# A change to a kernel

A Trainium2 kernel in raw Bass. Each change is traced through the code before it is run; then its result is given, and at the end why.

## The inputs

The reference program's inputs, by name, type and shape:

~~~text
x: float32 [64, 128, 128]
adj: float32 [64, 128, 128]
nodemask: float32 [64, 128]
L0_gnn_W: float32 [128, 128]
L0_gnn_a: float32 [4, 64]
L1_gnn_eps: float32 [1]
L1_gnn_W1: float32 [128, 256]
L1_gnn_b1: float32 [256]
L1_gnn_W2: float32 [256, 128]
L1_gnn_b2: float32 [128]
L2_gnn_weight: float32 [128, 128]
L2_gnn_bias: float32 [128]
L3_gnn_weight: float32 [5, 128, 128]
L3_gnn_w_ih: float32 [384, 128]
L3_gnn_w_hh: float32 [384, 128]
L3_gnn_b_ih: float32 [384]
L3_gnn_b_hh: float32 [384]
~~~

## The kernel

This version passes the check below. Parts that the changes do not touch are left out, as marked.

~~~python
from contextlib import ExitStack
import concourse.bass as bass
from concourse import mybir
from concourse.alu_op_type import AluOpType as ALU
ACT = mybir.ActivationFunctionType
AXIS = mybir.AxisListType
F32 = mybir.dt.float32
F16 = mybir.dt.float16
BF16 = mybir.dt.bfloat16
I32 = mybir.dt.int32
GRAPHS, NODES, DIM = 64, 128, 128
HEADS = 4
HEAD_DIM = DIM // HEADS
HIDDEN = 256
GRU_STEPS = 5
GATES = 3
GROUP = 4
GROUPS = GRAPHS // GROUP
COLS = GROUP * NODES
STREAMS = 2
PAIRS = GROUPS // STREAMS
BANKS = 4
SLOTS = STREAMS * GRU_STEPS
LOOP_FROM = 2
EPS = 1e-5
SLOPE = 0.2
MASKED = -(2.0 ** 120)
LO_ROW = 32
SCALE_EXP = 12
SCORE_EXP = 7
LEAST = 2.0 ** -60
def mm(nc, out, lhsT, rhs, start=True, stop=True):
    return nc.tensor.matmul(out, lhsT, rhs, start=start, stop=stop)
def build(nc, io):
    with ExitStack() as ctx:
        def sb(name, shape, dt=F32):
            return ctx.enter_context(nc.sbuf_tensor(name, shape, dt))
        t = {}
        t["x"] = sb("x_all", [128, GRAPHS, DIM])
        t["edges"] = sb("edges", [128, GRAPHS, NODES], F16)
        t["h0T"] = sb("h0T", [128, GRAPHS, NODES])
        t["ident"] = sb("ident", [128, 128])
        t["ident16"] = sb("ident16", [128, 128], F16)
# ... lines 44 to 55 left out
        t["gru_w"] = sb("gru_w", [128, 2, GRU_STEPS + 1, GATES * DIM], F16)
        t["gates_b"] = sb("gates_b", [128, 9])
        t["mask"] = sb("mask", [128, GRAPHS])
        psum = ctx.enter_context(nc.psum_tensor("psum", [128, STREAMS, BANKS, 512], F32))
        prologue(nc, io, t, psum)
        first_layers(nc, io, t, psum)
        gru_layer(nc, io, t, psum)
B_R, B_Z, B_NZ, B_IN, B_HN, UNSCALE, N_UNSCALE, SCALE, E_UNSCALE = range(9)
def prologue(nc, io, t, psum):
    with ExitStack() as ctx:
        def sb(name, shape, dt=F32):
            return ctx.enter_context(nc.sbuf_tensor(name, shape, dt))
        def sem(name):
            return ctx.enter_context(nc.semaphore(name))
# ... lines 70 to 89 left out
        turned = sem("weights_transposed")
# ... lines 91 to 96 left out
        P = psum[:, :, :, :].rearrange("p s b c -> p (s b) c")
# ... lines 98 to 119 left out
        @block.sync
        def _(sp):
            for out, in_ in loads:
                sp.dma_start(out, in_).then_inc(loaded, 16)
            with nc.allow_non_contiguous_dma(reason="bias vectors of 256 or 384 numbers, one per partition"):
                for out, in_ in columns:
                    sp.dma_start(out, in_).then_inc(loaded, 16)
        @block.gpsimd
        def _(pool):
            for k, eye in enumerate((t["ident"], t["ident16"], t["identb"])):
                pool.memset(eye[:, :], 0.0).then_inc(glink, 1)
                pool.wait_ge(glink, k + 1)
                pool.affine_select(out=eye[:, :], in_=eye[:, :], compare_op=ALU.not_equal, fill=1.0, base=0,
                                   pattern=[[-1, 128]], channel_multiplier=1).then_inc(made, 1)
            pool.memset(ones[:, :], 1.0).then_inc(made, 1)
            links = 3
            for pick, row in ((t["pick_i"], 0), (t["pick_j"], HEADS)):
                pool.memset(pick[:, :, :], 0.0).then_inc(glink, 1)
                links += 1
                for part in (0, LO_ROW):
                    pool.wait_ge(glink, links)
                    pool.affine_select(out=pick[:, :, :], in_=pick[:, :, :], compare_op=ALU.not_equal, fill=1.0,
                                       base=-(row + part), pattern=[[-1, HEADS], [0, 128]],
                                       channel_multiplier=1).then_inc(glink, 1)
                    links += 1
        @block.tensor
        def _(pe):
            pe.wait_ge(made, 4)
            pe.wait_ge(loaded, all_loaded)
            sources = [gw[:, l, :] for l in range(GRU_STEPS)] + [wi[:, k, :] for k in range(GATES)] + \
                      [wh[:, k, :] for k in range(GATES)]
            for k, src in enumerate(sources):
                nc.tensor.transpose(P[:, k // 4, k % 4 * 128:(k % 4 + 1) * 128], src, t["ident"][:, :])
            nc.tensor.transpose(P[:, 2, 384:384 + GRAPHS], nm[:, :], t["ident"][0:64, 0:64]).then_inc(turned, 1)
            pe.wait_ge(kept, 1)
            for l in range(GRU_STEPS):
                last = mm(nc, P[:, 3 + l, 0:GATES * DIM], gwT[:, l, :], wiT[:, :])
            last.then_inc(fused, 1)
            pe.wait_ge(maxed, 1)
            nc.tensor.transpose(P[0:1, 0, 0:128], top[:, 0:1], t["ident"][:, :])
            nc.tensor.transpose(P[0:1, 0, 128:256], top[:, 1:2], t["ident"][:, :]).then_inc(scale_step, 1)
            pe.wait_ge(maxed, 2)
            mm(nc, P[:, 1, 0:2], ones[:, :], top1[:, 0:2]).then_inc(scale_step, 1)
        @block.vector
        def _(dve):
# ... lines 165 to 182 left out
            linked(v.tensor_copy(gb[:, B_IN:B_IN + 1], bi[:, 2:3]))
            dve.wait_ge(turned, 1)
            v.tensor_copy(gwT[:, 0:4, :], P[:, 0, :].rearrange("p (l e) -> p l e", l=4))
            v.tensor_copy(gwT[:, 4, :], P[:, 1, 0:128])
# ... lines 187 to 193 left out
            v.tensor_reduce(top[:, 0:1], gf[:, :, :].rearrange("p l c -> p (l c)"), AXIS.X, ALU.max,
                            apply_absolute_value=True).then_inc(maxed, 1)
            dve.wait_ge(scale_step, 1)
            linked(v.tensor_reduce(top1[:, 2:4], P[0:1, 0, 0:256].rearrange("p (k c) -> p k c", k=2), AXIS.X, ALU.max))
            v.tensor_scalar(top1[:, 0:2], top1[:, 2:4], LEAST, None, ALU.max).then_inc(maxed, 1)
            dve.wait_ge(scale_step, 2)
            for k, (exp, scale, unscale) in enumerate(((SCALE_EXP, gb[:, SCALE:SCALE + 1], gb[:, UNSCALE:UNSCALE + 1]),
# ... lines 201 to 216 left out
def first_layers(nc, io, t, psum):
    with ExitStack() as ctx:
        def one(name, shape, dt=F32):
            return ctx.enter_context(nc.sbuf_tensor(name, shape, dt))
        def two(name, shape, dt=F32):
            return [one(f"{name}{s}", shape, dt) for s in range(2)]
        def sem(name):
            return ctx.enter_context(nc.semaphore(name))
        LAYERS = range(4)
# ... lines 226 to 249 left out
        passed = {e: sem(f"{e}_passed") for e in ("vector", "scalar", "gpsimd")}
# ... lines 251 to 282 left out
        z_psum = [sem(f"z_psum{n}") for n in range(2)]
        z_ready = [sem(f"z_ready{n}") for n in range(2)]
# ... lines 285 to 290 left out
        B_LATE, B_TURN, B_HW, B_WIDE = 4, 5, 6, 7
        P = psum[:, :, :, :].rearrange("p s b c -> p (s b) c")
        BACKS = 4
        class Group:
            def __init__(self, p, q, back):
                self.p, self.q, self.back = p, q, back
                self.number = p * 2 + (q - back)
# ... lines 298 to 310 left out
        def xs(group):
            return t["x"][:, group.all, :]
        def flat(x):
            return x.rearrange("p g n -> p (g n)")
        def slots(eng, slot):
            def one_slot(p, q):
                def at(back):
                    group = Group(p, q, back)
                    return group if group.exists else None
                slot(at)
            for p in range(LOOP_FROM):
                for q in range(2):
                    one_slot(p, q)
            with eng.Fori(LOOP_FROM, GROUPS // 2) as p:
                for q in range(2):
                    one_slot(p, q)
            for q in range(BACKS - 1):
                one_slot(GROUPS // 2, q)
# ... lines 329 to 340 left out
        def _(sp):
            def load(p, first):
                for q in range(2):
                    group = Group(p, q, 0)
                    if not first:
                        sp.wait_ge(x_loaded[q], 16 * p)
                    sp.dma_start(xs(group), io["x"][group.all].rearrange("g n d -> n g d")).then_inc(x_loaded[q], 16)
                    if not first:
                        sp.wait_ge(adjT_psum, group.before(2).count)
                        sp.wait_ge(gone_ready, group.before(2).count)
                        sp.wait_ge(edges_ready, group.before(2).count)
                    sp.dma_start(adj[q][:, :, :], io["adj"][group.all].rearrange("g n m -> n g m"))\
                        .then_inc(adj_loaded[q], 16)
            load(0, True)
            with sp.Fori(1, GROUPS // 2) as p:
                load(p, False)
# ... lines 357 to 379 left out
            def slot(at):
                if at(1):
                    add_self(at(1))
                if at(2):
                    bias(at(2), 1, t["b3"])
                if at(0):
                    less_max(at(0), 0)
                    less_max(at(0), 1)
                    less_max(at(0), 2)
                if at(1):
                    bias(at(1), 0, t["b2"])
                if at(0):
                    less_max(at(0), 3)
                    add_attended(at(0))
# ... lines 394 to 402 left out
                    last = nc.tensor.transpose(P[:, bank, g * 128:(g + 1) * 128], src[:, g, :], t["ident"][:, :])
# ... lines 404 to 438 left out
                    last = nc.tensor.transpose(P[:, g, h * 128:(h + 1) * 128], prob[:, g, h, :], t["ident"][:, :])
# ... lines 440 to 448 left out
            def neighbours(group, n, bank, near, signal):
                pe.wait_ge(y_ready[n + 1], group.count)
                pe.wait_ge(signal, group.count)
                if n == 1:
                    wait_users(pe, (h0T_kept, group.before(1)))
                for g in range(GROUP):
                    last = mm(nc, P[:, bank, g * 128:(g + 1) * 128], y[n + 1][:, g, :], near[:, g, :])
                last.then_inc(z_psum[n], 1)
# ... lines 457 to 481 left out
            def slot(at):
                if at(1):
                    turn_prob(at(1), 2)
                if at(2):
                    out_0(at(2))
                if at(0):
                    turn_y0(at(0))
                if at(1):
                    turn_prob(at(1), 3)
                    for g in range(GROUP):
                        attend(at(1), g)
                if at(0):
                    score_terms(at(0))
                if at(1):
                    turn_adj(at(1))
                if at(3):
                    turn_y3(at(3))
                if at(0):
                    scores(at(0), 0)
                    scores(at(0), 1)
                    scores(at(0), 2)
                if at(2):
                    neighbours(at(2), 1, B_LATE, adjT[at(2).odd], adjT_ready)
                if at(0):
                    scores(at(0), 3)
                    project(at(0))
                if at(2):
                    out_1(at(2))
                if at(1):
                    neighbours(at(1), 0, B_TURN, adjT1[at(1).odd], adjT1_ready)
                if at(0):
                    turn_prob(at(0), 0)
                if at(1):
                    hidden(at(1), 0, B_WIDE)
                    hidden(at(1), 1, B_TURN)
                if at(0):
                    turn_prob(at(0), 1)
            pe.wait_ge(constants, 3)
            slots(pe, slot)
        @block.scalar
        def _(act):
            a = nc.scalar
            wait_apart = apart(act, "scalar")
            def rstd_of(group, n):
                act.wait_ge(var_ready[n], group.count)
                a.activation(log_var[n][:, :], mean_var[n][:, :, 1], ACT.Ln, bias=eps_col[:, 0:1]).then_inc(log_done[n], 1)
                act.wait_ge(log_done[n], group.count)
                a.activation(rstd[n][:, :], log_var[n][:, :], ACT.Exp, scale=-0.5).then_inc(rstd_ready[n], 1)
            def normalise(group, n):
                wait_apart(shift_ready[n], group.count)
# ... lines 532 to 535 left out
            def keep_hT(group):
                act.wait_ge(yT_psum, group.count)
                if group.before(1).exists:
                    act.wait_ge(e_psum, group.before(1).count)
                    act.wait_ge(hW_psum, group.before(1).count)
                a.activation(hT[:, :], P[:, B_TURN, :], ACT.Relu).then_inc(hT_ready, 1)
            def keep_e(group):
                act.wait_ge(e_psum, group.count)
                if group.before(2).exists:
                    act.wait_ge(score_ready, group.before(2).graph_count(GROUP - 1))
                a.copy(e_parts[group.odd][:, :], P[:, B_WIDE, :]).then_inc(e_hi, 1)
            def keep_hW(group):
                act.wait_ge(hW_psum, group.count)
                if group.before(2).exists:
                    act.wait_ge(att_psum, group.before(2).count)
                a.copy(hW[group.odd][:, :, :, 0:HEAD_DIM],
                       P[:, B_HW, :].rearrange("p (g h d) -> p g h d", g=GROUP, h=HEADS)).then_inc(hW_ready, 1)
            def keep_adjT(group):
                act.wait_ge(adjT_psum, group.count)
                if group.before(2).exists:
                    act.wait_ge(z_psum[1], group.before(2).count)
                a.copy(flat(adjT[group.odd][:, :, :]), P[:, B_TURN, :]).then_inc(adjT_ready, 1)
            def slope(group, g):
                act.wait_ge(score_ready, group.graph_count(g))
                a.activation(prob[:, g, :, :].rearrange("p h m -> p (h m)"), P[:, g, :], ACT.Copy, scale=SLOPE)\
                    .then_inc(sloped, 1)
            def exponential(group, g):
                act.wait_ge(shifted, group.graph_count(g))
                a.activation(prob[:, g, :, :], prob[:, g, :, :], ACT.Exp, scale=t["gates_b"][:, E_UNSCALE:E_UNSCALE + 1])\
                    .then_inc(exp_done, 1)
            def keep_probT(group, g):
                act.wait_ge(probT_psum, group.graph_count(g))
                a.copy(probT[:, g, :, :].rearrange("p h n -> p (h n)"), P[:, g, :]).then_inc(probT_act, 1)
            def keep_z(group, n, bank):
                act.wait_ge(z_psum[n], group.count)
                a.copy(flat(zT[n][:, :, :]), P[:, bank, :]).then_inc(z_ready[n], 1)
            def keep_hidden(group, k, bank):
                act.wait_ge(hid_psum[k], group.count)
                a.activation(hid[:, k, :], P[:, bank, :], ACT.Relu, bias=t["b1"][:, k:k + 1]).then_inc(hid_ready[k], 1)
            def slot(at):
                if at(1):
                    exponential(at(1), 1)
                    exponential(at(1), 2)
                if at(2):
                    keep_hidden(at(2), 0, B_WIDE)
                    keep_hidden(at(2), 1, B_TURN)
                if at(0):
                    rstd_of(at(0), 0)
                if at(1):
                    keep_hW(at(1))
                if at(3):
                    rstd_of(at(3), 3)
                if at(1):
                    exponential(at(1), 3)
                    keep_probT(at(1), 0)
                    keep_probT(at(1), 2)
                if at(0):
                    keep_hT(at(0))
                if at(3):
                    normalise(at(3), 3)
                if at(2):
                    rstd_of(at(2), 2)
                if at(0):
                    keep_e(at(0))
                if at(1):
                    keep_adjT(at(1))
                if at(2):
                    normalise(at(2), 2)
                if at(0):
                    slope(at(0), 0)
                    slope(at(0), 1)
                if at(1):
                    rstd_of(at(1), 1)
                if at(0):
                    slope(at(0), 2)
                if at(2):
                    keep_z(at(2), 1, B_LATE)
                if at(1):
                    normalise(at(1), 1)
                if at(0):
                    slope(at(0), 3)
                    exponential(at(0), 0)
                if at(1):
                    keep_z(at(1), 0, B_TURN)
            act.preload_act_table_set("natural_log_exp_and_others")
            act.wait_ge(constants, 3)
            slots(act, slot)
        @block.vector
        def _(dve):
            v = nc.vector
            wait_apart = apart(dve, "vector")
            def moments(group, n, signal, count):
                wait_apart(signal, count)
# ... lines 629 to 655 left out
                v.tensor_scalar(t["edges"][:, group.all, :], adj[group.odd][:, :, :], 0.0, None, ALU.not_equal)\
                    .then_inc(edges_ready, 1)
            def keep_e_lo(group):
                dve.wait_ge(e_hi, group.count)
                v.tensor_tensor(e_parts[group.odd][LO_ROW:2 * LO_ROW, :], P[LO_ROW:2 * LO_ROW, B_WIDE, :],
                                e_parts[group.odd][LO_ROW:2 * LO_ROW, :], ALU.subtract).then_inc(e_lo, 1)
            def leaky(group, g):
                row = prob[:, g, :, :].rearrange("p h m -> p (h m)")
# ... lines 664 to 671 left out
            def divide(group):
# ... lines 673 to 676 left out
                v.tensor_tensor(att[:, :, :, :], sums[:, :, :, 0:HEAD_DIM],
                                rsum[:, :, :].unsqueeze(3).to_broadcast([128, GROUP, HEADS, HEAD_DIM]),
                                ALU.mult).then_inc(att_done, 1)
            def add_out(group, n, bank):
                dve.wait_ge(out_psum[n], group.count)
                dve.wait_ge(biased[n], group.count)
                v.tensor_tensor(xs(group), P[:, bank, :].rearrange("p (g d) -> p g d", g=GROUP), xs(group), ALU.add)\
                    .then_inc(x_added[n], 1)
            def keep_h0T(group):
                dve.wait_ge(h0T_psum, group.count)
                v.tensor_copy(t["h0T"][:, group.all, :], P[:, B_LATE, :].rearrange("p (g n) -> p g n", g=GROUP))\
                    .then_inc(h0T_kept, 1)
            def slot(at):
                if at(1):
                    row_max(at(1), 2)
# ... lines 692 to 734 left out
            slots(dve, slot)
def gru_layer(nc, io, t, psum):
    with ExitStack() as ctx:
        def pair(name, shape, dt=F32):
            return [ctx.enter_context(nc.sbuf_tensor(f"{name}{s}", shape, dt)) for s in range(STREAMS)]
        def sem(name):
            return ctx.enter_context(nc.semaphore(name))
        h = pair("h", [128, COLS])
        hp = pair("h_parts", [128, 2, COLS], F16)
        hn = pair("h_nodes", [128, 2, GROUP, DIM], F16)
        tp = pair("t_parts", [128, 2, COLS], F16)
        r = pair("r", [128, COLS])
        z = pair("z", [128, COLS])
        zc = pair("zc", [128, COLS])
        zh = pair("zh", [128, COLS])
        cand = pair("cand", [128, COLS])
        new = pair("new", [128, COLS])
        out = pair("out", [128, GROUP, DIM])
        hi_ready = sem("hi_ready")
        lo_ready = sem("lo_ready")
        turned = sem("turned")
        nodes_ready = sem("nodes_ready")
        t_psum = sem("t_psum")
        t_hi = sem("t_hi")
        t_lo = sem("t_lo")
        r_psum = sem("r_psum")
        z_psum = sem("z_psum_gru")
        n_psum = sem("n_psum")
        r_ready = sem("r_ready")
        z_ready = sem("z_ready_gru")
        zc_ready = sem("zc_ready")
        zh_ready = sem("zh_ready")
        gated = sem("gated")
        summed = sem("summed")
        cand_ready = sem("cand_ready")
        mixed = sem("mixed")
        h_ready = sem("h_ready")
        back_psum = sem("back_psum")
        out_ready = sem("out_ready")
        stored = [sem(f"stored{s}") for s in range(STREAMS)]
        R, Z, N, T = range(BANKS)
        LAST = SLOTS - STREAMS
        gb = t["gates_b"]
        def col(i):
            return gb[:, i:i + 1]
        def at(p, k):
            return (p - 1, k + SLOTS) if k < 0 else (p + 1, k - SLOTS) if k >= SLOTS else (p, k)
        def nth(p, k):
            return p * SLOTS + (k + 1)
        def group_nth(p, s):
            return p * STREAMS + (s + 1)
        def group(p, s):
            return bass.ds(p * (STREAMS * GROUP) + s * GROUP, GROUP)
        def by_graph(x):
            return x.rearrange("p (g n) -> p g n", g=GROUP)
        def h_in(p, k):
            return t["h0T"][:, group(p, k), :] if k < STREAMS else by_graph(h[k % 2][:, :])
        def pairs(eng, pair_of_slots):
            pair_of_slots(0, False, True)
            with eng.Fori(1, PAIRS - 1) as p:
                pair_of_slots(p, True, True)
            pair_of_slots(PAIRS - 1, True, False)
        block = ctx.enter_context(nc.Block())
        @block.tensor
        def _(pe):
            def gate(bank, which, step, parts, terms, start=False, stop=False):
                for n, (w, m) in enumerate(terms):
                    last = mm(nc, bank, t["gru_w"][:, w, step, which * DIM:(which + 1) * DIM], parts[:, m, :],
                              start and n == 0, stop and n == len(terms) - 1)
                return last
            HI, LO = [(0, 0), (1, 0)], [(0, 1)]
            def back(p, s):
                pe.wait_ge(h_ready, nth(p, LAST + s))
                for g in range(GROUP):
                    last = nc.tensor.transpose(psum[:, s, N, g * 128:(g + 1) * 128], h[s][:, g * 128:(g + 1) * 128],
                                               t["ident"][:, :])
                last.then_inc(back_psum, 1)
            def slot(p, k, before):
                s, step = k % 2, k // 2
                bank = [psum[:, s, b, :] for b in range(BANKS)]
                turn = bank[T].bitcast(F16).rearrange("p (m g c) -> p m g c", m=2, g=GROUP)
                if k < STREAMS and before:
                    back(p - 1, s)
                pe.wait_ge(hi_ready, nth(p, k))
                for g in range(GROUP):
                    nc.tensor.transpose(turn[:, 0, g, :], hp[s][:, 0, g * 128:(g + 1) * 128], t["ident16"][:, :])
                gate(bank[R], 0, GRU_STEPS, hp[s], HI, start=True)
                pe.wait_ge(lo_ready, nth(p, k))
                for g in range(GROUP):
                    last = nc.tensor.transpose(turn[:, 1, g, :], hp[s][:, 1, g * 128:(g + 1) * 128], t["ident16"][:, :])
                last.then_inc(turned, 1)
                gate(bank[R], 0, GRU_STEPS, hp[s], LO)
                gate(bank[Z], 1, GRU_STEPS, hp[s], HI + LO, start=True)
                pe.wait_ge(nodes_ready, nth(p, k))
                for g in range(GROUP):
                    for m in range(2):
                        last = mm(nc, bank[T][:, g * 128:(g + 1) * 128], hn[s][:, m, g, :],
                                  t["edges"][:, p * (STREAMS * GROUP) + (s * GROUP + g), :], m == 0, m == 1)
                last.then_inc(t_psum, 1)
                if k < STREAMS and before:
                    pe.wait_ge(out_ready, group_nth(p - 1, s))
                gate(bank[N], 2, GRU_STEPS, hp[s], HI + LO, start=True, stop=True)
                pe.wait_ge(t_hi, nth(p, k))
                gate(bank[R], 0, step, tp[s], HI)
                gate(bank[Z], 1, step, tp[s], HI[:1])
                pe.wait_ge(t_lo, nth(p, k))
                gate(bank[R], 0, step, tp[s], LO, stop=True).then_inc(r_psum, 1)
                gate(bank[Z], 1, step, tp[s], HI[1:] + LO, stop=True).then_inc(z_psum, 1)
                gate(bank[T], 2, step, tp[s], HI + LO, start=True, stop=True).then_inc(n_psum, 1)
            def pair_of_slots(p, before, after):
                for k in range(SLOTS):
                    slot(p, k, before)
            pairs(pe, pair_of_slots)
            for s in range(STREAMS):
                back(PAIRS - 1, s)
        @block.scalar
        def _(act):
            def candidate(p, k):
                act.wait_ge(summed, nth(p, k))
                nc.scalar.activation(cand[k % 2][:, :], new[k % 2][:, :], ACT.Tanh, bias=col(B_IN), scale=col(UNSCALE))\
                    .then_inc(cand_ready, 1)
            def pair_of_slots(p, before, after):
                for k in range(SLOTS):
                    s = k % 2
                    if k or before:
                        candidate(*at(p, k - 1))
                    act.wait_ge(t_psum, nth(p, k))
                    nc.scalar.copy(tp[s][:, 0, :], psum[:, s, T, :]).then_inc(t_hi, 1)
                    act.wait_ge(r_psum, nth(p, k))
                    nc.scalar.activation(r[s][:, :], psum[:, s, R, :], ACT.Sigmoid, bias=col(B_R), scale=col(UNSCALE))\
                        .then_inc(r_ready, 1)
                    act.wait_ge(z_psum, nth(p, k))
                    nc.scalar.activation(z[s][:, :], psum[:, s, Z, :], ACT.Sigmoid, bias=col(B_Z), scale=col(UNSCALE))\
                        .then_inc(z_ready, 1)
                    nc.scalar.activation(zc[s][:, :], psum[:, s, Z, :], ACT.Sigmoid, bias=col(B_NZ),
                                         scale=col(N_UNSCALE)).then_inc(zc_ready, 1)
            act.preload_act_table_set("sigmoid_and_others")
            pairs(act, pair_of_slots)
            candidate(PAIRS - 1, SLOTS - 1)
        @block.gpsimd
        def _(pool):
            with pool.Fori(0, PAIRS) as p:
                for k in range(SLOTS):
                    s = k % 2
                    pool.wait_ge(z_ready, nth(p, k))
                    pool.tensor_tensor(by_graph(zh[s][:, :]), by_graph(z[s][:, :]), h_in(p, k), ALU.mult)\
                        .then_inc(zh_ready, 1)
                    pool.wait_ge(mixed, nth(p, k))
                    pool.wait_ge(zh_ready, nth(p, k))
                    pool.tensor_tensor(h[s][:, :], cand[s][:, :], zh[s][:, :], ALU.add).then_inc(h_ready, 1)
        @block.vector
        def _(dve):
            v = nc.vector
            def split_hi(p, k):
                hi = hp[k % 2][:, 0, :]
                if k < STREAMS:
                    v.tensor_copy(by_graph(hi), h_in(p, k)).then_inc(hi_ready, 1)
                else:
                    dve.wait_ge(mixed, nth(p, k - STREAMS))
                    dve.wait_ge(zh_ready, nth(p, k - STREAMS))
                    v.tensor_tensor(hi, cand[k % 2][:, :], zh[k % 2][:, :], ALU.add).then_inc(hi_ready, 1)
            def split_lo(p, k):
                if k >= STREAMS:
                    dve.wait_ge(h_ready, nth(p, k - STREAMS))
                dve.wait_ge(hi_ready, nth(p, k))
                v.tensor_tensor(by_graph(hp[k % 2][:, 1, :]), h_in(p, k), by_graph(hp[k % 2][:, 0, :]), ALU.subtract)\
                    .then_inc(lo_ready, 1)
            def add_input(p, k):
                s = k % 2
                dve.wait_ge(gated, nth(p, k))
                dve.wait_ge(n_psum, nth(p, k))
                v.tensor_tensor(new[s][:, :], psum[:, s, T, :], r[s][:, :], ALU.add).then_inc(summed, 1)
            def mix(p, k):
                s = k % 2
                dve.wait_ge(cand_ready, nth(p, k))
                dve.wait_ge(zc_ready, nth(p, k))
                v.tensor_tensor(cand[s][:, :], cand[s][:, :], zc[s][:, :], ALU.mult).then_inc(mixed, 1)
            def finish(p, s):
                dve.wait_ge(back_psum, group_nth(p, s))
                dve.wait_ge(stored[s], 16 * p + 16)
                for g in range(GROUP):
                    graph = p * (STREAMS * GROUP) + (s * GROUP + g)
                    last = v.scalar_tensor_tensor(out[s][:, g, :], psum[:, s, N, g * 128:(g + 1) * 128],
                                                  t["mask"][:, bass.ds(graph, 1)], t["x"][:, graph, :],
                                                  ALU.mult, ALU.add)
                last.then_inc(out_ready, 1)
            def pair_of_slots(p, before, after):
                for k in range(SLOTS):
                    s = k % 2
                    tail = k > 0 or before
                    if tail:
                        add_input(*at(p, k - 1))
                    dve.wait_ge(turned, nth(p, k))
                    v.tensor_copy(hn[s][:, :, :, :].rearrange("p m g c -> p (m g c)"), psum[:, s, T, :].bitcast(F16))\
                        .then_inc(nodes_ready, 1)
                    if k < STREAMS and before:
                        finish(p - 1, s)
                    if tail:
                        mix(*at(p, k - 1))
                    dve.wait_ge(t_hi, nth(p, k))
                    v.tensor_tensor(tp[s][:, 1, :], psum[:, s, T, :], tp[s][:, 0, :], ALU.subtract).then_inc(t_lo, 1)
                    if k + 1 < SLOTS or after:
                        split_hi(*at(p, k + 1))
                        split_lo(*at(p, k + 1))
                    dve.wait_ge(r_ready, nth(p, k))
                    v.scalar_tensor_tensor(r[s][:, :], psum[:, s, N, :], col(B_HN), r[s][:, :], ALU.add, ALU.mult)\
                        .then_inc(gated, 1)
            for s in range(STREAMS):
                dve.sem_inc(stored[s], 16)
            split_hi(0, 0)
            split_lo(0, 0)
            pairs(dve, pair_of_slots)
            add_input(PAIRS - 1, SLOTS - 1)
            mix(PAIRS - 1, SLOTS - 1)
            for s in range(STREAMS):
                finish(PAIRS - 1, s)
        @block.sync
        def _(sp):
            with sp.Fori(0, PAIRS) as p:
                for s in range(STREAMS):
                    sp.wait_ge(out_ready, group_nth(p, s))
                    sp.dma_start(io["out"][group(p, s)].rearrange("g n d -> n g d"), out[s][:, :, :])\
                        .then_inc(stored[s], 16)
            for s in range(STREAMS):
                sp.wait_ge(stored[s], 16 * PAIRS + 16)
NAMES = ["x", "adj", "nodemask", "L0_gnn_W", "L0_gnn_a", "L1_gnn_eps", "L1_gnn_W1", "L1_gnn_b1", "L1_gnn_W2",
         "L1_gnn_b2", "L2_gnn_weight", "L2_gnn_bias", "L3_gnn_weight", "L3_gnn_w_ih", "L3_gnn_w_hh", "L3_gnn_b_ih",
         "L3_gnn_b_hh"]
def kernel(**inputs):
# ... lines 964 to 968 left out
    for name in NAMES:
        a = np.ascontiguousarray(inputs[name])
        arrays[f"in_{name}"] = a
        io[name] = nc.dram_tensor(f"in_{name}", a.shape, mybir.dt.from_np(a.dtype), kind="ExternalInput").ap()
    io["out"] = nc.dram_tensor("out_x", (GRAPHS, NODES, DIM), F32, kind="ExternalOutput").ap()
# ... lines 974 to 977 left out
~~~

## The check

Each version is built for the chip and then run in the instruction-level simulator with its race detector on. The run must end, and the outputs must be finite and agree with the reference within bounds. A version can fail by a data race, a semaphore race, a deadlock, NaN or inf, wrong values, a read of memory that it has not written, or a refusal by the build. The simulator fills memory that was never written with NaN and refuses most reads of bytes that still belong to an earlier tile.

## Change 1, to the kernel above

~~~diff
--- before.py
+++ after.py
@@ -17,8 +17,8 @@
 GROUP = 4
 GROUPS = GRAPHS // GROUP
 COLS = GROUP * NODES
-STREAMS = 2
-PAIRS = GROUPS // STREAMS
+STREAMS = 4
+ROUNDS = GROUPS // STREAMS
 BANKS = 4
 SLOTS = STREAMS * GRU_STEPS
 LOOP_FROM = 2
@@ -56,7 +56,7 @@
         t["gru_w"] = sb("gru_w", [128, 2, GRU_STEPS + 1, GATES * DIM], F16)
         t["gates_b"] = sb("gates_b", [128, 9])
         t["mask"] = sb("mask", [128, GRAPHS])
-        psum = ctx.enter_context(nc.psum_tensor("psum", [128, STREAMS, BANKS, 512], F32))
+        psum = ctx.enter_context(nc.psum_tensor("psum", [128, 2, BANKS, 512], F32))
         prologue(nc, io, t, psum)
         first_layers(nc, io, t, psum)
         gru_layer(nc, io, t, psum)
@@ -735,21 +735,21 @@
             slots(dve, slot)
 def gru_layer(nc, io, t, psum):
     with ExitStack() as ctx:
-        def pair(name, shape, dt=F32):
+        def each(name, shape, dt=F32):
             return [ctx.enter_context(nc.sbuf_tensor(f"{name}{s}", shape, dt)) for s in range(STREAMS)]
         def sem(name):
             return ctx.enter_context(nc.semaphore(name))
-        h = pair("h", [128, COLS])
-        hp = pair("h_parts", [128, 2, COLS], F16)
-        hn = pair("h_nodes", [128, 2, GROUP, DIM], F16)
-        tp = pair("t_parts", [128, 2, COLS], F16)
-        r = pair("r", [128, COLS])
-        z = pair("z", [128, COLS])
-        zc = pair("zc", [128, COLS])
-        zh = pair("zh", [128, COLS])
-        cand = pair("cand", [128, COLS])
-        new = pair("new", [128, COLS])
-        out = pair("out", [128, GROUP, DIM])
+        hp = each("h_parts", [128, 2, COLS], F16)
+        hn = each("h_nodes", [128, 2, GROUP, DIM], F16)
+        tp = each("t_parts", [128, 2, COLS], F16)
+        r = each("r", [128, COLS])
+        z = each("z", [128, COLS])
+        zc = each("zc", [128, COLS])
+        zh = each("zh", [128, COLS])
+        cand = each("cand", [128, COLS])
+        new = each("new", [128, COLS])
+        final = each("final", [128, GROUP, NODES])
+        out = each("out", [128, GROUP, DIM])
         hi_ready = sem("hi_ready")
         lo_ready = sem("lo_ready")
         turned = sem("turned")
@@ -759,6 +759,7 @@
         t_lo = sem("t_lo")
         r_psum = sem("r_psum")
         z_psum = sem("z_psum_gru")
+        h_share = sem("h_share")
         n_psum = sem("n_psum")
         r_ready = sem("r_ready")
         z_ready = sem("z_ready_gru")
@@ -769,194 +770,219 @@
         cand_ready = sem("cand_ready")
         mixed = sem("mixed")
         h_ready = sem("h_ready")
+        passed = {e: sem(f"{e}_passed_gru") for e in ("vector", "gpsimd")}
+        final_kept = sem("final_kept")
         back_psum = sem("back_psum")
         out_ready = sem("out_ready")
         stored = [sem(f"stored{s}") for s in range(STREAMS)]
         R, Z, N, T = range(BANKS)
-        LAST = SLOTS - STREAMS
         gb = t["gates_b"]
         def col(i):
             return gb[:, i:i + 1]
-        def at(p, k):
-            return (p - 1, k + SLOTS) if k < 0 else (p + 1, k - SLOTS) if k >= SLOTS else (p, k)
-        def nth(p, k):
-            return p * SLOTS + (k + 1)
-        def group_nth(p, s):
+        class Slot:
+            def __init__(self, p, i, s, back):
+                self.now = (p, i, s)
+                self.count = p * SLOTS + i * STREAMS + (s - back + 1)
+                self.exists = not (isinstance(p, int) and isinstance(i, int)) or 0 < self.count <= SLOTS * ROUNDS
+                if s < back:
+                    s += STREAMS
+                    if isinstance(i, int) and i == 0:
+                        p, i = p - 1, GRU_STEPS
+                    i = i - 1
+                self.p, self.step, self.s = p, i, s - back
+                self.bank = [psum[:, self.s % 2, b, :] for b in range(BANKS)]
+                self.graph = p * (STREAMS * GROUP) + self.s * GROUP
+        def group_count(p, s):
             return p * STREAMS + (s + 1)
         def group(p, s):
             return bass.ds(p * (STREAMS * GROUP) + s * GROUP, GROUP)
+        def state(slot):
+            return t["h0T"][:, group(slot.p, slot.s), :]
         def by_graph(x):
             return x.rearrange("p (g n) -> p g n", g=GROUP)
-        def h_in(p, k):
-            return t["h0T"][:, group(p, k), :] if k < STREAMS else by_graph(h[k % 2][:, :])
-        def pairs(eng, pair_of_slots):
-            pair_of_slots(0, False, True)
-            with eng.Fori(1, PAIRS - 1) as p:
-                pair_of_slots(p, True, True)
-            pair_of_slots(PAIRS - 1, True, False)
+        def slots(eng, slot):
+            def one_slot(p, i, s, ended):
+                def at(back):
+                    found = Slot(p, i, s, back)
+                    return found if found.exists else None
+                slot(at, s, ended)
+            def later_steps(p):
+                with eng.Fori(1, GRU_STEPS) as i:
+                    for s in range(STREAMS):
+                        one_slot(p, i, s, None)
+            for s in range(STREAMS):
+                one_slot(0, 0, s, None)
+            later_steps(0)
+            with eng.Fori(1, ROUNDS) as p:
+                for s in range(STREAMS):
+                    one_slot(p, 0, s, p - 1)
+                later_steps(p)
+            for s in range(STREAMS):
+                one_slot(ROUNDS, 0, s, ROUNDS - 1)
         block = ctx.enter_context(nc.Block())
         @block.tensor
         def _(pe):
-            def gate(bank, which, step, parts, terms, start=False, stop=False):
-                for n, (w, m) in enumerate(terms):
+            def gate(bank, which, step, parts, start=False, stop=False):
+                for n, (w, m) in enumerate([(0, 0), (1, 0), (0, 1)]):
                     last = mm(nc, bank, t["gru_w"][:, w, step, which * DIM:(which + 1) * DIM], parts[:, m, :],
-                              start and n == 0, stop and n == len(terms) - 1)
+                              start and n == 0, stop and n == 2)
                 return last
-            HI, LO = [(0, 0), (1, 0)], [(0, 1)]
+            def turn_parts(now, two_before):
+                turn = now.bank[T].bitcast(F16).rearrange("p (m g c) -> p m g c", m=2, g=GROUP)
+                if two_before:
+                    pe.wait_ge(summed, two_before.count)
+                pe.wait_ge(hi_ready, now.count)
+                for m in range(2):
+                    if m == 1:
+                        pe.wait_ge(lo_ready, now.count)
+                    for g in range(GROUP):
+                        last = nc.tensor.transpose(turn[:, m, g, :], hp[now.s][:, m, g * 128:(g + 1) * 128],
+                                                   t["ident16"][:, :])
+                last.then_inc(turned, 1)
+            def neighbours(now):
+                pe.wait_ge(nodes_ready, now.count)
+                for g in range(GROUP):
+                    for m in range(2):
+                        last = mm(nc, now.bank[T][:, g * 128:(g + 1) * 128], hn[now.s][:, m, g, :],
+                                  t["edges"][:, now.graph + g, :], m == 0, m == 1)
+                last.then_inc(t_psum, 1)
             def back(p, s):
-                pe.wait_ge(h_ready, nth(p, LAST + s))
-                for g in range(GROUP):
-                    last = nc.tensor.transpose(psum[:, s, N, g * 128:(g + 1) * 128], h[s][:, g * 128:(g + 1) * 128],
-                                               t["ident"][:, :])
+                pe.wait_ge(final_kept, group_count(p, s))
+                pe.wait_ge(gated, p * SLOTS + (SLOTS + s - 2 + 1))
+                for g in range(GROUP):
+                    last = nc.tensor.transpose(psum[:, s % 2, N, g * 128:(g + 1) * 128],
+                                               final[s][:, g, :], t["ident"][:, :])
                 last.then_inc(back_psum, 1)
-            def slot(p, k, before):
-                s, step = k % 2, k // 2
-                bank = [psum[:, s, b, :] for b in range(BANKS)]
-                turn = bank[T].bitcast(F16).rearrange("p (m g c) -> p m g c", m=2, g=GROUP)
-                if k < STREAMS and before:
-                    back(p - 1, s)
-                pe.wait_ge(hi_ready, nth(p, k))
-                for g in range(GROUP):
-                    nc.tensor.transpose(turn[:, 0, g, :], hp[s][:, 0, g * 128:(g + 1) * 128], t["ident16"][:, :])
-                gate(bank[R], 0, GRU_STEPS, hp[s], HI, start=True)
-                pe.wait_ge(lo_ready, nth(p, k))
-                for g in range(GROUP):
-                    last = nc.tensor.transpose(turn[:, 1, g, :], hp[s][:, 1, g * 128:(g + 1) * 128], t["ident16"][:, :])
-                last.then_inc(turned, 1)
-                gate(bank[R], 0, GRU_STEPS, hp[s], LO)
-                gate(bank[Z], 1, GRU_STEPS, hp[s], HI + LO, start=True)
-                pe.wait_ge(nodes_ready, nth(p, k))
-                for g in range(GROUP):
-                    for m in range(2):
-                        last = mm(nc, bank[T][:, g * 128:(g + 1) * 128], hn[s][:, m, g, :],
-                                  t["edges"][:, p * (STREAMS * GROUP) + (s * GROUP + g), :], m == 0, m == 1)
-                last.then_inc(t_psum, 1)
-                if k < STREAMS and before:
-                    pe.wait_ge(out_ready, group_nth(p - 1, s))
-                gate(bank[N], 2, GRU_STEPS, hp[s], HI + LO, start=True, stop=True)
-                pe.wait_ge(t_hi, nth(p, k))
-                gate(bank[R], 0, step, tp[s], HI)
-                gate(bank[Z], 1, step, tp[s], HI[:1])
-                pe.wait_ge(t_lo, nth(p, k))
-                gate(bank[R], 0, step, tp[s], LO, stop=True).then_inc(r_psum, 1)
-                gate(bank[Z], 1, step, tp[s], HI[1:] + LO, stop=True).then_inc(z_psum, 1)
-                gate(bank[T], 2, step, tp[s], HI + LO, start=True, stop=True).then_inc(n_psum, 1)
-            def pair_of_slots(p, before, after):
-                for k in range(SLOTS):
-                    slot(p, k, before)
-            pairs(pe, pair_of_slots)
-            for s in range(STREAMS):
-                back(PAIRS - 1, s)
+            def slot(at, s, ended):
+                two_before = at(2)
+                if at(0):
+                    turn_parts(at(0), two_before)
+                if at(1):
+                    pe.wait_ge(t_lo, at(1).count)
+                    gate(at(1).bank[R], 0, at(1).step, tp[at(1).s], stop=True).then_inc(r_psum, 1)
+                    gate(at(1).bank[T], 2, at(1).step, tp[at(1).s], start=True, stop=True).then_inc(n_psum, 1)
+                if ended is not None:
+                    if s == 2 and not at(0):
+                        pe.wait_ge(out_ready, group_count(ended, 0))
+                    if s == 3 and not at(0):
+                        pe.wait_ge(out_ready, group_count(ended, 1))
+                    back(ended, s)
+                if at(0):
+                    if two_before:
+                        pe.wait_ge(zc_ready, two_before.count)
+                    gate(at(0).bank[Z], 1, GRU_STEPS, hp[s], start=True)
+                    neighbours(at(0))
+                if at(1):
+                    gate(at(1).bank[Z], 1, at(1).step, tp[at(1).s], stop=True).then_inc(z_psum, 1)
+                if at(0):
+                    if two_before:
+                        pe.wait_ge(r_ready, two_before.count)
+                    gate(at(0).bank[R], 0, GRU_STEPS, hp[s], start=True)
+                    if ended is not None:
+                        pe.wait_ge(out_ready, group_count(ended, s))
+                    gate(at(0).bank[N], 2, GRU_STEPS, hp[s], start=True, stop=True).then_inc(h_share, 1)
+            slots(pe, slot)
         @block.scalar
         def _(act):
-            def candidate(p, k):
-                act.wait_ge(summed, nth(p, k))
-                nc.scalar.activation(cand[k % 2][:, :], new[k % 2][:, :], ACT.Tanh, bias=col(B_IN), scale=col(UNSCALE))\
-                    .then_inc(cand_ready, 1)
-            def pair_of_slots(p, before, after):
-                for k in range(SLOTS):
-                    s = k % 2
-                    if k or before:
-                        candidate(*at(p, k - 1))
-                    act.wait_ge(t_psum, nth(p, k))
-                    nc.scalar.copy(tp[s][:, 0, :], psum[:, s, T, :]).then_inc(t_hi, 1)
-                    act.wait_ge(r_psum, nth(p, k))
-                    nc.scalar.activation(r[s][:, :], psum[:, s, R, :], ACT.Sigmoid, bias=col(B_R), scale=col(UNSCALE))\
+            a = nc.scalar
+            def slot(at, s, ended):
+                if ended is not None:
+                    act.wait_ge(h_ready, ended * SLOTS + (SLOTS + s + 1))
+                    a.copy(final[s][:, :, :], t["h0T"][:, group(ended, s), :]).then_inc(final_kept, 1)
+                if at(0):
+                    act.wait_ge(t_psum, at(0).count)
+                    a.copy(tp[s][:, 0, :], at(0).bank[T]).then_inc(t_hi, 1)
+                if at(1):
+                    one = at(1)
+                    act.wait_ge(z_psum, one.count)
+                    a.activation(z[one.s][:, :], one.bank[Z], ACT.Sigmoid, bias=col(B_Z), scale=col(UNSCALE))\
+                        .then_inc(z_ready, 1)
+                    a.activation(zc[one.s][:, :], one.bank[Z], ACT.Sigmoid, bias=col(B_NZ), scale=col(N_UNSCALE))\
+                        .then_inc(zc_ready, 1)
+                    act.wait_ge(summed, one.count)
+                    a.activation(cand[one.s][:, :], new[one.s][:, :], ACT.Tanh, bias=col(B_IN), scale=col(UNSCALE))\
+                        .then_inc(cand_ready, 1)
+                if at(0):
+                    act.wait_ge(r_psum, at(0).count)
+                    a.activation(r[s][:, :], at(0).bank[R], ACT.Sigmoid, bias=col(B_R), scale=col(UNSCALE))\
                         .then_inc(r_ready, 1)
-                    act.wait_ge(z_psum, nth(p, k))
-                    nc.scalar.activation(z[s][:, :], psum[:, s, Z, :], ACT.Sigmoid, bias=col(B_Z), scale=col(UNSCALE))\
-                        .then_inc(z_ready, 1)
-                    nc.scalar.activation(zc[s][:, :], psum[:, s, Z, :], ACT.Sigmoid, bias=col(B_NZ),
-                                         scale=col(N_UNSCALE)).then_inc(zc_ready, 1)
             act.preload_act_table_set("sigmoid_and_others")
-            pairs(act, pair_of_slots)
-            candidate(PAIRS - 1, SLOTS - 1)
+            slots(act, slot)
         @block.gpsimd
         def _(pool):
-            with pool.Fori(0, PAIRS) as p:
-                for k in range(SLOTS):
-                    s = k % 2
-                    pool.wait_ge(z_ready, nth(p, k))
-                    pool.tensor_tensor(by_graph(zh[s][:, :]), by_graph(z[s][:, :]), h_in(p, k), ALU.mult)\
+            def slot(at, s, ended):
+                if at(0):
+                    now = at(0)
+                    pool.wait_ge(z_ready, now.count)
+                    pool.sem_inc(passed["gpsimd"], 1)
+                    pool.tensor_tensor(by_graph(zh[s][:, :]), by_graph(z[s][:, :]), state(now), ALU.mult)\
                         .then_inc(zh_ready, 1)
-                    pool.wait_ge(mixed, nth(p, k))
-                    pool.wait_ge(zh_ready, nth(p, k))
-                    pool.tensor_tensor(h[s][:, :], cand[s][:, :], zh[s][:, :], ALU.add).then_inc(h_ready, 1)
+                    pool.wait_ge(mixed, now.count)
+                    pool.wait_ge(zh_ready, now.count)
+                    pool.sem_inc(passed["gpsimd"], 1)
+                    pool.tensor_tensor(state(now), by_graph(cand[s][:, :]), by_graph(zh[s][:, :]), ALU.add)\
+                        .then_inc(h_ready, 1)
+            pool.sem_inc(h_ready, STREAMS)
+            slots(pool, slot)
         @block.vector
         def _(dve):
             v = nc.vector
-            def split_hi(p, k):
-                hi = hp[k % 2][:, 0, :]
-                if k < STREAMS:
-                    v.tensor_copy(by_graph(hi), h_in(p, k)).then_inc(hi_ready, 1)
-                else:
-                    dve.wait_ge(mixed, nth(p, k - STREAMS))
-                    dve.wait_ge(zh_ready, nth(p, k - STREAMS))
-                    v.tensor_tensor(hi, cand[k % 2][:, :], zh[k % 2][:, :], ALU.add).then_inc(hi_ready, 1)
-            def split_lo(p, k):
-                if k >= STREAMS:
-                    dve.wait_ge(h_ready, nth(p, k - STREAMS))
-                dve.wait_ge(hi_ready, nth(p, k))
-                v.tensor_tensor(by_graph(hp[k % 2][:, 1, :]), h_in(p, k), by_graph(hp[k % 2][:, 0, :]), ALU.subtract)\
-                    .then_inc(lo_ready, 1)
-            def add_input(p, k):
-                s = k % 2
-                dve.wait_ge(gated, nth(p, k))
-                dve.wait_ge(n_psum, nth(p, k))
-                v.tensor_tensor(new[s][:, :], psum[:, s, T, :], r[s][:, :], ALU.add).then_inc(summed, 1)
-            def mix(p, k):
-                s = k % 2
-                dve.wait_ge(cand_ready, nth(p, k))
-                dve.wait_ge(zc_ready, nth(p, k))
-                v.tensor_tensor(cand[s][:, :], cand[s][:, :], zc[s][:, :], ALU.mult).then_inc(mixed, 1)
             def finish(p, s):
-                dve.wait_ge(back_psum, group_nth(p, s))
+                dve.wait_ge(back_psum, group_count(p, s))
                 dve.wait_ge(stored[s], 16 * p + 16)
                 for g in range(GROUP):
                     graph = p * (STREAMS * GROUP) + (s * GROUP + g)
-                    last = v.scalar_tensor_tensor(out[s][:, g, :], psum[:, s, N, g * 128:(g + 1) * 128],
+                    last = v.scalar_tensor_tensor(out[s][:, g, :], psum[:, s % 2, N, g * 128:(g + 1) * 128],
                                                   t["mask"][:, bass.ds(graph, 1)], t["x"][:, graph, :],
                                                   ALU.mult, ALU.add)
                 last.then_inc(out_ready, 1)
-            def pair_of_slots(p, before, after):
-                for k in range(SLOTS):
-                    s = k % 2
-                    tail = k > 0 or before
-                    if tail:
-                        add_input(*at(p, k - 1))
-                    dve.wait_ge(turned, nth(p, k))
-                    v.tensor_copy(hn[s][:, :, :, :].rearrange("p m g c -> p (m g c)"), psum[:, s, T, :].bitcast(F16))\
+            def slot(at, s, ended):
+                if at(0):
+                    dve.wait_ge(h_ready, at(0).count)
+                    dve.sem_inc(passed["vector"], 1)
+                    v.tensor_copy(by_graph(hp[s][:, 0, :]), state(at(0))).then_inc(hi_ready, 1)
+                if at(2):
+                    two = at(2)
+                    dve.wait_ge(gated, two.count)
+                    dve.wait_ge(n_psum, two.count)
+                    v.tensor_tensor(new[two.s][:, :], two.bank[T], r[two.s][:, :], ALU.add).then_inc(summed, 1)
+                if at(0):
+                    dve.wait_ge(hi_ready, at(0).count)
+                    v.tensor_tensor(by_graph(hp[s][:, 1, :]), state(at(0)), by_graph(hp[s][:, 0, :]), ALU.subtract)\
+                        .then_inc(lo_ready, 1)
+                if at(1):
+                    one = at(1)
+                    dve.wait_ge(t_hi, one.count)
+                    v.tensor_tensor(tp[one.s][:, 1, :], one.bank[T], tp[one.s][:, 0, :], ALU.subtract).then_inc(t_lo, 1)
+                if at(0):
+                    dve.wait_ge(turned, at(0).count)
+                    v.tensor_copy(hn[s][:, :, :, :].rearrange("p m g c -> p (m g c)"), at(0).bank[T].bitcast(F16))\
                         .then_inc(nodes_ready, 1)
-                    if k < STREAMS and before:
-                        finish(p - 1, s)
-                    if tail:
-                        mix(*at(p, k - 1))
-                    dve.wait_ge(t_hi, nth(p, k))
-                    v.tensor_tensor(tp[s][:, 1, :], psum[:, s, T, :], tp[s][:, 0, :], ALU.subtract).then_inc(t_lo, 1)
-                    if k + 1 < SLOTS or after:
-                        split_hi(*at(p, k + 1))
-                        split_lo(*at(p, k + 1))
-                    dve.wait_ge(r_ready, nth(p, k))
-                    v.scalar_tensor_tensor(r[s][:, :], psum[:, s, N, :], col(B_HN), r[s][:, :], ALU.add, ALU.mult)\
+                if at(2):
+                    two = at(2)
+                    dve.wait_ge(cand_ready, two.count)
+                    dve.wait_ge(zc_ready, two.count)
+                    v.tensor_tensor(cand[two.s][:, :], cand[two.s][:, :], zc[two.s][:, :], ALU.mult).then_inc(mixed, 1)
+                if ended is not None:
+                    finish(ended, s)
+                if at(1):
+                    one = at(1)
+                    dve.wait_ge(r_ready, one.count)
+                    dve.wait_ge(h_share, one.count)
+                    v.scalar_tensor_tensor(r[one.s][:, :], one.bank[N], col(B_HN), r[one.s][:, :], ALU.add, ALU.mult)\
                         .then_inc(gated, 1)
             for s in range(STREAMS):
                 dve.sem_inc(stored[s], 16)
-            split_hi(0, 0)
-            split_lo(0, 0)
-            pairs(dve, pair_of_slots)
-            add_input(PAIRS - 1, SLOTS - 1)
-            mix(PAIRS - 1, SLOTS - 1)
-            for s in range(STREAMS):
-                finish(PAIRS - 1, s)
+            slots(dve, slot)
         @block.sync
         def _(sp):
-            with sp.Fori(0, PAIRS) as p:
+            with sp.Fori(0, ROUNDS) as p:
                 for s in range(STREAMS):
-                    sp.wait_ge(out_ready, group_nth(p, s))
+                    sp.wait_ge(out_ready, group_count(p, s))
                     sp.dma_start(io["out"][group(p, s)].rearrange("g n d -> n g d"), out[s][:, :, :])\
                         .then_inc(stored[s], 16)
             for s in range(STREAMS):
-                sp.wait_ge(stored[s], 16 * PAIRS + 16)
+                sp.wait_ge(stored[s], 16 * ROUNDS + 16)
 NAMES = ["x", "adj", "nodemask", "L0_gnn_W", "L0_gnn_a", "L1_gnn_eps", "L1_gnn_W1", "L1_gnn_b1", "L1_gnn_W2",
          "L1_gnn_b2", "L2_gnn_weight", "L2_gnn_bias", "L3_gnn_weight", "L3_gnn_w_ih", "L3_gnn_w_hh", "L3_gnn_b_ih",
          "L3_gnn_b_hh"]
~~~

### Trace

1. The diff, hunk by hunk.
- `STREAMS = 4`, `ROUNDS = GROUPS // STREAMS` = 16 // 4 = 4, `SLOTS` = 20.
- `psum` keeps shape [128, 2, 4, 512].
- Per-stream buffers go from two to four; `h` goes, `final` comes; the state lives in `t["h0T"]`.
- New semaphores: `h_share`, `passed` (vector, gpsimd), `final_kept`.
- `Slot`, `slots` replace `at`, `nth`, `pairs`; nested `Fori` loops.
- PE, ACT, Pool and DVE bodies are rewritten around at(0), at(1), at(2) and `ended`.

2. Space. Per stream per partition: hp, hn, tp take 2 KiB each (2·512·2 B), r, z, zc, zh, cand, new, final, out take 2 KiB each: 11·2 KiB = 22 KiB, times 4 = 88 KiB. Persistent printed: x 32768, edges 16384, h0T 32768, ident 512, ident16 256, gru_w 2·6·384·2 = 9216, gates_b 36, mask 256. These sum to 92196 B, plus 90112 gives 182308 B, about 178 KiB of the roughly 208 KiB usable. Lines 44 to 55 hold ident-like, pick and weight tensors of unknown size; about 30 KiB remain. The printed names there (identb, pick_i, pick_j, b1, b2, b3) are small, so no refusal is shown.

3. Counts. `Slot.count` = p·20 + i·4 + s − back + 1. At (0,0,0): at(0).count 1, at(1).count 0, so absent. At (0,0,1): at(1) = 1, at(2) = 0, absent. At (1,0,0) with register p, at(1): s becomes 4, p−1, i = 4, s = 3, count 20; right. With register i at s = 0, at(2): i−1, s = 2; right. In the drain, p = 4, i = 0: at(0).count 81 > 80 for s = 0, absent; at(1) at s = 0 has 80; at(2) has 79 at s = 0 and 80 at s = 1. At s = 2, at(2) = 81, absent. `ROUNDS * SLOTS` = 80. Register cases always exist, in p from 1 to 3 or i from 1 to 4. Correct. In `later_steps(0)` p is 0 while i is a register, and nothing there is absent: (0,1,0) at(2) has count 3.

4. Does `ended` being falsy matter at p−1 = 0? The code uses `is not None`, so round 0 counts. In the drain `ended` = 3.

5. The first trip. `pool.sem_inc(h_ready, STREAMS)` sets 4. DVE at slot count c waits `h_ready >= c`; the h update of slot n raises it to 4 + n. Slot c of a later step needs slot c−4's state: 4 + (c−4) = c. Consistent. `final` at (p,0,s): waits ended·20 + 20 + s + 1, reached by slot ended·20 + 17 + s, the last step of stream s. Right.

6. Can `h_ready` be a semaphore race? Pool raises it by `sem_inc` on the sequencer, then by completions on the same queue; the first Pool op follows DVE's pass of earlier waits. Pool slot n increments after waits on `mixed` n, which on DVE lies in slot n+2, after the `h_ready >= n+2` wait. For n = 1 DVE has passed `h_ready >= 3`. The increments are all from one engine in one order. This closes.

7. A slot cycle for DVE, PE and ACT: slot c.
DVE: h_ready(c), hi; gated(c−2), n_psum(c−2), summed(c−2); lo(c); t_hi(c−1), t_lo(c−1); turned(c), nodes(c); cand(c−2), mixed(c−2); finish; r_ready(c−1), h_share(c−1), gated(c−1).
PE: summed(c−2), hi, lo, turned(c); t_lo(c−1), r_psum(c−1), n_psum(c−1); back; zc_ready(c−2), Z start, nodes(c), t_psum(c); z_psum(c−1); r_ready(c−2), R start, N, h_share(c).
ACT: final; t_psum(c), t_hi(c); z_psum(c−1), zc; summed(c−1), cand(c−1); r_psum(c), r_ready(c).

8. Deadlock trace. ACT in slot c waits `summed` c−1, which DVE posts in slot c+1 after gated(c−1) (slot c) and n_psum(c−1) (PE slot c). DVE's slot c+1 starts with h_ready(c+1), which needs Pool slot c−3, needing mixed(c−3), DVE slot c−1. Then cand(c−1) lets ACT reach r_psum(c), PE slot c+1, which needs t_lo(c), DVE slot c+1, needing t_hi(c), already posted. DVE slot c+1 then takes turned(c+1) from PE, nodes, cand(c−1), mixed, and r_ready(c). DVE slot c's r_ready(c−1) comes from ACT slot c−1, whose cand(c−2) needs summed(c−2) in DVE slot c. It precedes the end of DVE slot c. No cycle.
h_ready(c+1) also needs z_ready(c−3), ACT slot c−2, and zh; earlier. PE's r_ready(c−2) is ACT slot c−2. Closed.

9. Drain and `finish`. At (p,0,s): PE back waits final_kept (ACT slot (p,0,s)), and gated of p·20 + 20 + s − 2 + 1 with ended p, i.e. the slot c−2 where c = 20(p+1)+s+1. Gated(c−2) is in DVE slot c−1. DVE finish in slot c needs back_psum; PE `back` precedes Z/nodes. ACT's `final` copy at c waits h_ready for slot c−4: mixed(c−4) in DVE slot c−2. Fine. PE's out_ready wait for N sits after nodes and z_psum(c−1); DVE finish at c needs cand(c−2), ACT slot c−1. ACT slot c−1 needs summed(c−2), earlier. Closed. In the drain s = 2, 3 without at(0): out_ready for streams 0 and 1 protect the N bank before overwrite by `back`. `gated` at s = 3 needs 80, met by DVE drain s = 0; fine.

10. PSUM banks, two slots apart sharing a bank set. T(c): `summed` c−2 gates the transposes. Z(c): zc_ready c−2. R(c): r_ready c−2. N(c) start: the previous reader is DVE's gated(c−2). Which wait orders it? In `ended` trips `back` waits gated(c−2). In others, `summed` c−2 follows gated(c−2) on the DVE queue with a wait on it, so `pe.wait_ge(summed, two_before.count)` covers it. `back` writes N at c after gated(c−2); h_share(c−2) is earlier. `finish(ended, s)` reads N before out_ready. At s = 2 `back` overwrites stream 0's N: in non-drain, slot s = 0's N matmul came after its out_ready wait, and gated(c−2) covers that reader.

11. Accumulation groups. R(c) starts in slot c and closes in slot c+1, alone in its bank; Z likewise. T: the transposes, then the neighbour matmuls with m == 0 start per 128-column piece. Each `start` clears the bank bits, but pieces finish m = 0 and m = 1 before the next, so nothing open is lost. Then the gate with start. T reads: hn copy is closed by nodes_ready; t_hi by ACT precedes t_lo (DVE waits t_hi); the gate waits t_lo. DVE's hn copy of T(c) and ACT's read are ordered by t_psum. Z is read twice on ACT alone.

12. SBUF reuse, four slots apart. hp[s] hi overwritten at c: readers are PE in slot c−4 and DVE's lo. h_ready(c) implies mixed(c−4), cand(c−4), summed(c−4), n_psum(c−4) of PE slot c−3, after N of slot c−4 on PE's in-order queue. Closed. tp[s]: written by ACT after t_psum(c); the old gate Z(c−4) ends at z_psum(c−4), before z_psum(c−1) in ACT order. hn: rewritten after turned(c). r[s]: old reader is add_input(c−4), summed; ACT waited on summed(c−1) just before. zc[s]: mix(c−4) read it; ACT writes zc for slot c−1, whose old reader is mixed(c−5). Order: z_psum(c−1) ← PE nodes_ready(c) ← DVE `h_ready >= c` ← Pool slot c−4, after mixed(c−4). z's old reader zh(c−5) is on Pool, earlier and completion-waited. cand(c−5): the h add must be complete; h_ready(c) gives it. new: old reader ACT cand, DVE waited cand_ready.

13. The in-place state. Pool writes state(now) at slot n; readers of the old state are DVE hi and lo at slot n, and Pool's zh (waited). mixed(n) is in DVE slot n+2, after turned(n), which needs lo_ready(n). `final` copies the state; the next round uses other columns. `final[s]` overwritten a round later: PE `back` completed long before via out_ready.

14. `passed` is only incremented, by `sem_inc`, and no printed line waits on it. Why does it exist? It puts a sequencer instruction between a wait and an op; no effect on values. Does its double use per Pool slot race? No waiter exists.

15. Engine rules. Pool touches SBUF only. DVE `hn` copy reads PSUM as F16 into SBUF. DVE ops take one PSUM input each: `two.bank[T]` with r, `one.bank[N]` with col and r. `now.bank[T].bitcast(F16)` slices as before. `t["edges"][:, now.graph + g, :]` with nested registers, `p * 16 + s * 4 + g`: the earlier text had the same form. `t["gru_w"][:, w, step, ...]` with a register step as stationary operand is new: offsets along the free dimension, i from 1 to 4, `i − 1` for s = 0. It is step 0 to 4, in bounds. The Trainium skill does not bar a register-held start address.

16. `stored` race: SP's DMA count for s reaches 16p+32 after 16p+16 is waited by DVE finish before the next out_ready; one DMA in flight per semaphore, from `dve.sem_inc(stored[s], 16)`. The first DMA follows out_ready, after DVE's wait. Closed.

17. Semaphore ordering with two incrementing engines occurs only on `stored`. `final_kept` (ACT), `h_share` (PE), `gated` (DVE) each have one. Completion order per engine is in issue order for ACT and DVE, which are strict FIFO as the Trainium skill's "TensorE: Matmul & The Clock Gate" states, and matmuls complete in program order. Pool's two increments go to different semaphores, each behind a wait.

18. Weighing. Riskiest is the N bank reuse, closed by `pe.wait_ge(summed, two_before.count)` and, at round ends, `pe.wait_ge(gated, ...)`. The second is the in-place state, closed through `lo_ready`, `turned` and `mixed`. The residual risk is the unseen space and the register-indexed weights. The forecast is a pass.

Verdict before the run: it passes the check (chance of passing: 72 in 100).

### Result

The version deadlocked.

~~~text
DeadlockException: Deadlock detected!
simulate(): machine quiescent with 13 timeline(s) still parked — deadlock:
  The program has branches, so an instruction said to be still to come may never run.
  Core 0: PE is stuck at I-3870 (Matmult, kernel.py:853): gated (Sem197) is 80 and must be >= 81. Everything found on this core that adds to it has run; DVE I-4955 (TensorScalarPtr, kernel.py:972) is the last in program order.
  Core 0: DVE is stuck at I-4969 (EventSemaphore, just before kernel.py:935): back_psum (Sem205) is 14 and must be >= 15. PE I-3873 (Matmult, kernel.py:853) would add 1, but comes 3 instructions after I-3870, where PE is stuck; 1 more instruction would add to it.
  Core 0: SP is stuck at I-5198 (FusedRegOps, just before kernel.py:982): out_ready (Sem206) is 14 and must be >= 15. DVE I-4973 (TensorScalarPtr, kernel.py:935) would add 1, but comes 4 instructions after I-4969, where DVE is stuck; 1 more instruction would add to it.
  Core 0: ACT is stuck at I-5041 (EventSemaphore, just after kernel.py:891): barrier_Pool_Activation_PE_DVE_SP_release (Sem97) is 0 and must be >= 1. PL I-5050 (EventSemaphore) would
~~~

## Trying a fix

PE waits for `gated` 81 and it stays at 80. In the drain trip `ended` is 3, and `back(3, 2)` computes 3·20 + (20 + 2 - 2 + 1) = 81; `s == 3` would ask for 82. Only 80 slots exist, so DVE posts its last `gated` in drain trip `s == 0`. DVE then waits in `finish(3, 2)` for `back_psum` 15, and SP for `out_ready` 15; the ACT line is cut. Change 1 added the unconditional wait in `back`. The wait must name slot c-2 only where that slot exists. `two_before` has exactly that count: 20(ended + 1) + s - 1, thus 79 and 80 in the drain, and it is absent at `s` 2 and 3. The wait therefore moves to the call, where `two_before` is at hand.

~~~diff
--- before.py
+++ after.py
@@ -849,5 +849,4 @@
             def back(p, s):
                 pe.wait_ge(final_kept, group_count(p, s))
-                pe.wait_ge(gated, p * SLOTS + (SLOTS + s - 2 + 1))
                 for g in range(GROUP):
                     last = nc.tensor.transpose(psum[:, s % 2, N, g * 128:(g + 1) * 128],
@@ -867,4 +866,6 @@
                     if s == 3 and not at(0):
                         pe.wait_ge(out_ready, group_count(ended, 1))
+                    if two_before:
+                        pe.wait_ge(gated, two_before.count)
                     back(ended, s)
                 if at(0):
~~~

Drain trips 2 and 3 no longer ask for `gated` 81 and 82. Their `back` still follows `out_ready` 13 and 14, the last reads of those N banks, and `final_kept` 15 and 16 need `h_ready` 83 and 84, which Pool's slots 79 and 80 supply. In the other trips the counts are unchanged. No space or increment is added. A wrong value or an error in the last two groups could still show, but the main body has already run. Chance of passing: 90 in 100.

The patched version passed the check.

The run confirms that the drain hung on the impossible `gated` targets and, though no chip ran it, that nothing was hidden behind them. The patch cures the fault: `back` keeps its wait wherever slot c-2 exists, and in the last two trips bank N stays guarded by the `out_ready` waits already in `slot`. No overlap or part of the change is given up. Guarding the wait inside `back` would serve as well.

## Why change 1 failed

The rule is the code's own arithmetic: a wait for at least a count can end only if the increments reach it, and `self.count <= SLOTS * ROUNDS` bounds those. Before the change, `back` waited for `h_ready` at `nth(p, LAST + s)`, a slot that always exists, and each stream had its own N bank. A chip would be expected to hang too: the Trainium skill's "Debugging Trainium Hangs" names unsatisfiable semaphore waits as a cause.

The trace in hindsight. Step 9 failed. It quoted the `gated` target, then wrote "`gated` at s = 3 needs 80, met by DVE drain s = 0". With p = 3 and s = 3 the expression gives 60 + 20 + 3 − 2 + 1 = 82; 80 belongs to s = 1. The target for s = 2 was never computed.

Step 3 already held the answer: it put the highest slot count at 80 and found `at(2)` to be 81, hence absent, at s = 2 of the drain. Step 9 equated the target with "the slot c−2" without asking whether that slot exists. The patched version makes that existence test, through `two_before`.

Step 10 repeats the error where it says that `back` writes N at c after gated(c−2): at s = 2 and 3 of the drain that count is never posted. Step 18 relies on that same wait to close the hazard at round ends, without asking whether the wait can end. Step 8's cycle search could not expose the fault, because it treats each awaited count as one some slot will post.

To carry over. When a rewritten software pipeline gains drain trips, compute each wait target written as a formula for every drain trip and compare it with the semaphore's final total. A wait not guarded by the existence test that guards its increments needs this most.
